# A change to a kernel

A Trainium2 kernel in raw Bass for eight cores. Each change is traced through the code before it is run; then its result is given, and at the end why.

## The inputs

From the reference program:

~~~python
kernel_name = 'mk_rec_standalone_d1_rec_r8_22a765'
~~~

The reference program's inputs, by name, type and shape, before any split over the cores:

~~~text
r_numeric_feats: float32 [1024, 13]
r_user_input: int32 [1024]
r_item_input: int32 [1024]
r_categorical_feats: int32 [1024, 26]
L0_rec_user_emb: float32 [12500, 64]
L0_rec_item_emb: float32 [12500, 64]
L0_rec_cat_tables: float32 [26, 1250, 64]
L0_rec_num_W: float32 [13, 64]
L0_rec_num_b: float32 [13, 64]
L0_rec_Wc: float32 [4, 2624, 2624]
L0_rec_bc: float32 [4, 2624]
L0_rec_W0: float32 [2624, 1024]
L0_rec_b0: float32 [1024]
L0_rec_Wh: float32 [3, 1024, 1024]
L0_rec_bh: float32 [3, 1024]
L0_rec_Wf: float32 [3648, 1]
L0_rec_bf: float32 [1]
~~~

## The kernel

This version passes the check below.

~~~python
import concourse.bass as bass
from concourse import mybir
from contextlib import ExitStack
from itertools import accumulate
P = 128
CORES = 8
BATCH = 1024
EMB, N_NUM, N_CAT, VOCAB, N_ROWS = 64, 13, 26, 1250, 12500
D = (2 + N_NUM + N_CAT) * EMB
MLP = 1024
NF = N_CAT + 2
FULL = D // P
HALF = D - FULL * P
HT = MLP // P
NUM0, CAT0 = 2 * EMB, (2 + N_NUM) * EMB
NUM_TILES = (CAT0 - NUM0 + P - 1) // P
L3_COLS = D + 2
SLOT = 2640
RAW, HEADS = 7, 4
BANK = 512
BLOCK = 32
FW_ROWS = P - 2
DENSE_BANK, TURN_BANK = 6, 7
CROSS = [438, 438, 436, 438, 438, 436]
CROSS_L3 = [512, 512, 352, 226, 512, 512]
N_CROSS = 6
XB = 438
LOOKED_UP = [0] + list(range(CAT0, D, P))
X0_GROUPS = [(0, 4), (4, 8), (8, 12), (12, 14)]
X_GROUPS = [(4 * q, 4 * q + 4) for q in range(5)] + [(20, 21)]
H_GROUPS = [(0, 4), (4, 8)]
N_GATHERS = [8, 8, 8, 4]
class Phase:
    def __init__(self, name, weight, source, chunks, bank0, tiles, col0=0, half=None, spans=(), closing=None,
                 cuts=None, loads=None, direct=()):
        self.name, self.weight, self.source, self.chunks, self.bank0 = name, weight, source, chunks, bank0
        self.cols, self.col0, self.tiles, self.half = sum(chunks), col0, tiles, half
        self.at = [sum(chunks[:c]) for c in range(len(chunks) + 1)]
        self.n_tiles, self.n_chunks = len(tiles), len(chunks)
        self.spans = [(0, len(chunks))] * (len(tiles) - len(spans)) + list(spans)
        self.closing = closing or {len(tiles) - 1}
        self.cuts, self.loads, self.direct = cuts or {}, loads or {}, direct
    def closes(self, t):
        return t in self.closing
    def width(self, t):
        if t == self.half:
            return self.at[self.n_chunks // 2]
        c0, c1 = self.spans[t]
        return self.at[c1] - self.at[c0]
    def cut(self, t, how):
        n, w = len(self.tiles[t]), self.width(t)
        if t not in how:
            return [(0, n * w)]
        if n > 1:
            return [(j * w, min(j + how[t], n) * w) for j in range(0, n, how[t])]
        ends = [self.at[c] for c in how[t]]
        return list(zip([0] + ends[:-1], ends))
    def pieces(self, t):
        return self.cut(t, self.cuts)
    def splits(self, t):
        return [] if t in self.direct else self.pieces(t)
    def transfers(self, t):
        return self.cut(t, self.loads)
def singles(rows, first=0):
    return [[(row, first + k)] for k, row in enumerate(rows)]
NUM_ROWS = list(range(NUM0, CAT0, P))
ALL_ROWS, H_ROWS = list(range(0, D, P)), list(range(0, MLP, P))
NUM_ORDER = singles(NUM_ROWS[:5]) + [[(NUM_ROWS[6], 6)], [(NUM_ROWS[5], 5)]]
X_ORDER = singles(ALL_ROWS[:19]) + [[(ALL_ROWS[20], 20)], [(ALL_ROWS[19], 19)]]
UP = singles(LOOKED_UP)
UP_FIVES = [[s for (s,) in UP[a:b]] for a, b in ((0, 5), (5, 10), (10, 14))]
H_FOURS = [[s for (s,) in singles(H_ROWS)[a:b]] for a, b in H_GROUPS]
NUM_PAIRS = [[(NUM_ROWS[k], k), (NUM_ROWS[k + 1], k + 1)] for k in (0, 2, 4)]
LAST = [s for (s,) in UP[6:]]
L3_BLOCKS = [(LAST[k:k + n], span) for span, sizes in (((0, 2), [2, 2, 2, 2]), ((4, 5), [4, 4]), ((5, 6), [4, 4]),
                                                       ((2, 3), [4, 4]), ((3, 4), [6, 2]))
             for k, n in zip(accumulate([0] + sizes), sizes)]
FULL_NUM = [(row, k) for k, row in enumerate(NUM_ROWS[:6])]
N3_BLOCKS = [(FULL_NUM[k:k + n], span) for n, span in ((3, (2, 4)), (2, (0, 2)), (2, (4, 6))) for k in range(0, 6, n)]
L3_CUTS = {**{t: 1 for t in range(6, 10)}, **{t: 2 for t in range(10, 16)}, 16: 3}
L3_LOADS = {t: 2 for t in range(12, 14)}
TWOS = [2, 4, 6]
PHASES = [
    Phase("NM", ("w0", 0), "num", [BANK, BANK], DENSE_BANK, NUM_PAIRS[:2] + [[(NUM_ROWS[6], 6)], NUM_PAIRS[2]], half=2),
    Phase("N0", ("wc", 0), "num", CROSS, 0, NUM_ORDER, half=5, cuts={6: TWOS}),
    Phase("L0", ("wc", 0), "x0", CROSS, 0, UP, cuts={13: TWOS}),
    Phase("Ma", ("w0", 0), "x0", [BANK], DENSE_BANK, UP_FIVES),
    Phase("Mb", ("w0", 0), "x0", [BANK], DENSE_BANK, UP_FIVES, col0=BANK),
    Phase("L1", ("wc", 1), "x1", CROSS, 0, X_ORDER, half=19, cuts={20: TWOS}),
    Phase("H0a", ("wh", 0), "h0", [BANK], DENSE_BANK, H_FOURS),
    Phase("H0b", ("wh", 0), "h0", [BANK], DENSE_BANK, H_FOURS, col0=BANK),
    Phase("L2", ("wc", 2), "x2", CROSS, 0, X_ORDER, half=19, cuts={20: TWOS}),
    Phase("H1a", ("wh", 1), "h1", [BANK], DENSE_BANK, H_FOURS),
    Phase("H1b", ("wh", 1), "h1", [BANK], DENSE_BANK, H_FOURS, col0=BANK),
    Phase("N3", ("w3t", 0), "num", CROSS_L3, 0, [[(NUM_ROWS[6], 6)]] + [slabs for slabs, _ in N3_BLOCKS], half=0,
          spans=[span for _, span in N3_BLOCKS], closing={2, 5, 8}, cuts={2: 1, 5: 1, 8: 1}),
    Phase("H2a", ("wh", 2), "h2", [BANK], DENSE_BANK, H_FOURS, cuts={0: 2, 1: 2}),
    Phase("H2b", ("wh", 2), "h2", [BANK], TURN_BANK, H_FOURS, col0=BANK, cuts={0: 2, 1: 2}),
    Phase("L3", ("w3t", 0), "y", CROSS_L3, 0, UP[:6] + [slabs for slabs, _ in L3_BLOCKS],
          spans=[span for _, span in L3_BLOCKS], closing={9, 11, 13, 15, 17},
          cuts={**{t: TWOS for t in range(6)}, **L3_CUTS}, loads=L3_LOADS, direct={17})]
DIRECT_AT = LAST[6][1]
PH = {ph.name: ph for ph in PHASES}
INSIDE = {("L1", 7): "Mb", ("L2", 7): "H0b", ("N3", 2): "H1b", ("N3", 6): "H2a", ("N3", 7): "H2b"}
ORDER = ["N0", "NM", "L0", "Ma", "L1", "H0a", "L2", "H1a", "N3", "L3"]
TILES = []
for _name in ORDER:
    for _t in range(PH[_name].n_tiles):
        if (_name, _t) in INSIDE:
            TILES += [(PH[INSIDE[(_name, _t)]], _k) for _k in range(PH[INSIDE[(_name, _t)]].n_tiles)]
        TILES.append((PH[_name], _t))
PIECES_BEFORE, PE_BEFORE, AT_STREAM = [0], [0], [0]
for _ph, _t in TILES:
    PIECES_BEFORE.append(PIECES_BEFORE[-1] + len(_ph.splits(_t)))
    PE_BEFORE.append(PE_BEFORE[-1] + (_ph.spans[_t][1] - _ph.spans[_t][0] if _ph.closes(_t) else 1))
    AT_STREAM.append(AT_STREAM[-1] + P * len(_ph.tiles[_t]) * _ph.width(_t))
IN_LOADS = [i for i, (_ph, _t) in enumerate(TILES) if len(_ph.transfers(_t)) > 1]
BIAS_ROW0, _row = {}, 0
for _name, _n in (("M", 8), ("L0", 21), ("L3", 21), ("L1", 21), ("L2", 21), ("H", 24), ("wf", 8)):
    BIAS_ROW0[_name] = _row
    _row += _n
N_BIAS_ROWS = _row
L1_AT, L2_AT, H_AT = 0, 32, 64
N_HB = 8
HB = {"H0a": 0, "H0b": 1, "H1a": 2, "H1b": 3, "H2a": 4, "H2b": 5, "wf": 6}
TURNS = {("N0", 6): [("x0", 0)], ("L0", 2): [("x0", 1)], ("L0", 5): [("x0", 2)], ("L0", 8): [("x0", 3)],
         ("Ma", 2): [("x1", 0)], ("L1", 1): [("x1", 1)], ("L1", 3): [("x1", 2)], ("L1", 5): [("x1", 3)],
         ("Mb", 0): [("x1", 4)], ("L1", 8): [("x1", 5)], ("L1", 10): [("h0", 0)], ("L1", 12): [("h0", 1)],
         ("L2", 0): [("x2", 0)], ("L2", 2): [("x2", 1)], ("L2", 4): [("x2", 2)], ("L2", 6): [("x2", 3)],
         ("H0b", 0): [("x2", 4)], ("L2", 8): [("x2", 5)], ("L2", 11): [("h1", 0)], ("L2", 13): [("h1", 1)],
         ("H1b", 1): [("h2", 0)], ("N3", 5): [("h2", 1)]}
PLACES = [(ph.name, t) for ph, t in TILES]
def later(at, n):
    return PLACES[PLACES.index(at) + n]
SPLIT_AFTER = {("N0", 6): 1, ("Ma", 2): 1, ("L1", 1): 1, ("L2", 0): 0, ("L2", 2): 1, ("N3", 5): 1}
SPLITS = {later(at, SPLIT_AFTER.get(at, 2)): groups for at, groups in TURNS.items()}
SPLITS.update({("L1", 15): [("y", 0)], ("L1", 17): [("y", 1)], ("L1", 19): [("y", 2)], ("L2", 9): [("y", 3)]})
IN_TURN = [g for ph, t in TILES for g in TURNS.get((ph.name, t), [])]
X_OUT = {("Ma", 2): "L0", ("L2", 0): "L1", ("N3", 0): "L2"}
X_KEPT, X_LATE = [3, 4, 5], {("L3", 3): 3, ("L3", 5): 4, ("L3", 6): 5}
X_DONE = {"L0": 0, "L1": N_CROSS, "L2": 2 * N_CROSS}
RELU_OUT = {("L1", 1): "Ma", ("L1", 8): "Mb", ("L2", 1): "H0a", ("L2", 8): "H0b", ("H1b", 0): "H1a", ("N3", 4): "H1b"}
RELU_NO = {"Ma": 1, "Mb": 2, "H0a": 3, "H0b": 4, "H1a": 5, "H1b": 6}
BANK_AFTER = {"Mb": 1, "H1b": 5, "H2a": 6}
LOGIT_OUT = {("N3", 7): [6], ("L3", 2): [7], ("L3", 11): [0], ("L3", 12): [1], ("L3", 13): [4]}
LOGIT_AT_END = [5, 2, 3]
DENSE_LOGIT = ("L3", 6)
FW_HEADS = {("NM", 1): ("N0", 0, 6), ("L0", 1): ("NM", 0, 2), ("N3", 5): ("N3", 2, 4), ("N3", 6): ("N3", 0, 2)}
FW_RESTS = {("NM", 2): ("N0", 0, 6), ("L0", 1): ("NM", 0, 2), ("N3", 5): ("N3", 2, 4), ("N3", 6): ("N3", 0, 2)}
FW_NO = {"N0": [1, 2, 3, 4, 5, 6], "NM": [7, 8], "N3": [11, 12, 9, 10, 13, 14]}
FW_PRODUCTS = {("L0", 13): [0, 1, 2, 3, 4, 5], ("N3", 8): [0, 1, 2, 3]}
FW_LAST = ("L3", 0), 2
NUM_PE, NUM_OUT = ("N0", 1), ("N0", 3)
BIAS_HEADS, BIAS_RESTS, V_SPLIT = ("N0", 0), ("N0", 0), ("N0", 2)
SCALE_F = ("L2", 16)
SPREAD_PE = {("L2", 12): 0, ("L2", 15): 1}
SPREAD_OUT = {("L2", 14): 0, ("L2", 17): 1}
ONES_X = ("N3", 1)
SP_BIAS_OUT, SP_FW_BIAS, SP_ROWS, SP_L3_BIAS = 12, 18, 20, 86
SMALL_AT, _col = {}, 0
for _name, _n in (("idx", NF), ("idx_c", 3 * NF), ("f", NUM_TILES * BLOCK), ("bias", P), ("ident", P), ("v", P),
                  ("marks", N_HB), ("wfc", len(LOOKED_UP)), ("f_wf", NUM_TILES)):
    SMALL_AT[_name] = (_col, _col + _n)
    _col += _n
SMALL_COLS = _col
def groups_of(kind):
    return X0_GROUPS if kind in ("x0", "y") else H_GROUPS if kind[0] == "h" else X_GROUPS
def group_holding(kind, pos):
    return [q for q, (a, b) in enumerate(groups_of(kind)) if a <= pos < b][0]
def chunk_reaching(pos):
    return [c for c in range(N_CROSS) if sum(CROSS[:c + 1]) >= min((pos + 1) * P, D)][0] + 1
def pe_after(i):
    return PE_BEFORE[i + 1]
def chunk_done(name, c):
    for i, (ph, t) in enumerate(TILES):
        if ph.name == name and ph.closes(t) and ph.spans[t][0] <= c < ph.spans[t][1]:
            return PE_BEFORE[i] + c - ph.spans[t][0] + 1
def build(nc, stream, table, small_in, fold, out):
    f32, f32r, i32 = mybir.dt.float32, mybir.dt.float32r, mybir.dt.int32
    ALU, ACT = mybir.AluOpType, mybir.ActivationFunctionType
    bias_dram = nc.dram_tensor("bias_parts", (2, N_BIAS_ROWS * P), f32, kind="Internal").ap()
    n_up = len(LOOKED_UP)
    with ExitStack() as ctx:
        def sb(name, shape, dt=f32):
            return ctx.enter_context(nc.sbuf_tensor(name, shape, dt))
        def sem(name):
            return ctx.enter_context(nc.semaphore(name))
        raw = sb("raw", [P, RAW, SLOT])
        w_lo = nc.alloc_sbuf_tensor_at("w_lo", [P, RAW, SLOT], f32r, offset=nc.sbuf_base - RAW * SLOT * 4)
        w_hi = sb("w_hi", [P, HEADS, SLOT], f32r)
        x0, x = sb("x0", [P, D]), sb("x", [P, D + HALF])
        h = sb("h", [P, MLP])
        st_hi = {"x0": sb("x0T_hi", [P, n_up, P], f32r), "x": sb("xT_hi", [P, FULL + 1, P], f32r),
                 "h": sb("hT_hi", [P, HT, P], f32r)}
        st_lo = {"x0": sb("x0T_lo", [P, n_up, P], f32r), "x": sb("xT_lo", [P, FULL + 1, P], f32r),
                 "h": sb("hT_lo", [P, HT, P], f32r)}
        small = sb("small", [P, SMALL_COLS])
        def part_of(name):
            return small[:, SMALL_AT[name][0]:SMALL_AT[name][1]]
        f_raw = part_of("f").rearrange("p (t c) -> p t c", c=BLOCK)
        f_blocks = sb("f_blocks", [P, NUM_TILES, 4, BLOCK], f32r)
        f_wf, v_raw, v = part_of("f_wf"), part_of("v"), sb("v", [P, P], f32r)
        fw_dense = st_hi["h"][:].rearrange("p t c -> p (t c)")
        fw_cross = st_hi["x"][:].rearrange("p t c -> p (t c)")
        wfh = sb("wfh", [P, MLP])
        y_tmp = wfh[:, 0:BANK]
        y_plain = sb("y_plain", [P, n_up - DIRECT_AT, P])
        wfc, ident = part_of("wfc"), part_of("ident")
        num_fold, feat = h[0:N_NUM + 1, 0:N_NUM * EMB], h[0:N_NUM + 1, N_NUM * EMB:N_NUM * EMB + P]
        bias, bias_hi, bias_lo = part_of("bias"), sb("bias_hi", [P, P], f32r), sb("bias_lo", [P, P], f32r)
        rows = sb("rows", [P, BANK], f32r)
        marks, sel = part_of("marks"), sb("sel", [P, N_HB, P], f32r)
        idx, idx_ok = part_of("idx").bitcast(i32), sb("idx_ok", [P, NF], i32)
        idx_c, idx_f = part_of("idx_c").rearrange("p (k n) -> p k n", k=3), sb("idx_f", [P, 3, NF])
        part, total, res = sb("part", [P, 8]), sb("total", [P, 1]), sb("res", [1, P])
        one, warm = sb("one", [1, 1]), sb("warm", [1, 1])
        ps = ctx.enter_context(nc.psum_tensor("ps", [P, 8, BANK], f32))
        s_small, s_fold, s_idx_ok = sem("s_small"), sem("s_fold"), sem("s_idx_ok")
        s_f_hi, s_f, s_f_scaled = sem("s_f_hi"), sem("s_f"), sem("s_f_scaled")
        s_v_hi, s_v = sem("s_v_hi"), sem("s_v")
        s_bias_split, s_bias_out = sem("s_bias_split"), sem("s_bias_out")
        s_fw_bias, s_l3_bias, s_rows = sem("s_fw_bias"), sem("s_l3_bias"), sem("s_rows")
        s_sel, s_one = sem("s_sel"), sem("s_one")
        s_spread, s_wfh = sem("s_spread"), sem("s_wfh")
        s_num_mm, s_num = sem("s_num_mm"), sem("s_num")
        s_gather = [sem(f"s_gather{q}") for q in range(len(N_GATHERS))]
        s_raw = [sem(f"s_raw{r}") for r in range(RAW)]
        s_load = {(i, n): sem(f"s_load{i}_{n}") for i in IN_LOADS
                  for n in range(len(TILES[i][0].transfers(TILES[i][1])))}
        s_hi, s_lo, s_pe = sem("s_hi"), sem("s_lo"), sem("s_pe")
        kinds = ("x0", "x1", "h0", "x2", "h1", "h2")
        s_turned = {k: sem(f"s_turned_{k}") for k in kinds}
        s_head = {k: sem(f"s_head_{k}") for k in kinds + ("y",)}
        s_rest = {k: sem(f"s_rest_{k}") for k in kinds + ("y",)}
        s_fw_hi, s_fw = sem("s_fw_hi"), sem("s_fw")
        s_x, s_x_kept, s_relu = sem("s_x"), sem("s_x_kept"), sem("s_relu")
        s_y_sum, s_y, s_y_kept = sem("s_y_sum"), sem("s_y"), sem("s_y_kept")
        s_part, s_total, s_logit, s_res, s_stored = sem("s_part"), sem("s_total"), sem("s_logit"), sem("s_res"), sem("s_stored")
        s_chain = sem("s_chain")
        block = ctx.enter_context(nc.Block())
        def slot(buf, i, a, b, where=slice(0, P)):
            return buf[where, i % buf.shape[1], a:b]
        def loaded(i, col):
            ph, t = TILES[i]
            if i in IN_LOADS:
                return s_load[(i, [n for n, (a, b) in enumerate(ph.transfers(t)) if a <= col < b][0])], 16
            return s_raw[i % RAW], 16 * len([j for j in range(i % RAW, i + 1, RAW) if j not in IN_LOADS])
        def stationary(kind):
            return "x0" if kind in ("x0", "y") else kind[0]
        @block.sync
        def _(sp):
            sp.dma_start(small[:], small_in).then_inc(s_small, 16)
            for i, (ph, t) in enumerate(TILES):
                if i == SP_BIAS_OUT:
                    sp.wait_ge(s_bias_split, 2)
                    for part_no, b in enumerate((bias_hi, bias_lo)):
                        sp.dma_start(bias_dram[part_no].rearrange("(p c) -> p c", c=P),
                                     b[0:N_BIAS_ROWS].bitcast(f32)).then_inc(s_bias_out, 16)
                if i == SP_FW_BIAS:
                    sp.wait_ge(s_bias_out, 32)
                    for name, fw, n in (("M", fw_dense, MLP), ("L0", fw_cross, D)):
                        r0 = BIAS_ROW0[name] * P
                        sp.dma_start(fw[FW_ROWS:P, 0:n].bitcast(f32), bias_dram[:, r0:r0 + n]).then_inc(s_fw_bias, 16)
                if i == SP_ROWS:
                    for name, p0, n, w in (("L1", L1_AT, N_CROSS, XB), ("L2", L2_AT, N_CROSS, XB), ("H", H_AT, N_HB, BANK)):
                        r0 = BIAS_ROW0[name] * P
                        for part_no in range(2):
                            sp.dma_start(rows[p0 + part_no * n:p0 + (part_no + 1) * n, 0:w].bitcast(f32),
                                         bias_dram[part_no, r0:r0 + n * w].rearrange("(c k) -> c k", k=w)
                                         ).then_inc(s_rows, 16)
                if i >= RAW:
                    sp.wait_ge(s_pe, pe_after(i - RAW))
                if i == SP_L3_BIAS:
                    r0 = BIAS_ROW0["L3"] * P
                    sp.dma_start(fw_cross[FW_ROWS:P, 0:L3_COLS].bitcast(f32), bias_dram[:, r0:r0 + L3_COLS]
                                 ).then_inc(s_l3_bias, 16)
                for a, b in ph.transfers(t):
                    src = stream[AT_STREAM[i] + P * a:AT_STREAM[i] + P * b].rearrange("(p c) -> p c", p=P)
                    sp.dma_start(slot(raw, i, a, b), src).then_inc(loaded(i, a)[0], 16)
            sp.wait_ge(s_res, 1)
            sp.dma_start(out.rearrange("p c -> c p"), res[:]).then_inc(s_stored, 16)
            sp.wait_ge(s_stored, 16)
        @block.gpsimd
        def _(pool):
            pool.wait_ge(s_idx_ok, 1)
            def gather(q, j, at):
                nc.gpsimd.indirect_dma_start(
                    out=x0[:, at:at + EMB], out_offset=None, in_=table,
                    in_offset=bass.IndirectOffsetOnAxis(ap=idx_ok[:, j:j + 1], axis=0)).then_inc(s_gather[q], 16)
            gather(0, N_CAT, 0)
            gather(0, N_CAT + 1, EMB)
            for j in range(N_CAT):
                gather((j + 2) // 8, j, CAT0 + j * EMB)
            pool.wait_ge(s_relu, RELU_NO["Mb"])
            for q, (a, b) in enumerate(X0_GROUPS):
                if q > 0:
                    pool.wait_ge(s_rest["y"], q)
                heads, rests = (s["x0"][:, a:b, :].rearrange("p t c -> p (t c)") for s in (st_hi, st_lo))
                nc.gpsimd.tensor_tensor(y_tmp[:, 0:(b - a) * P], heads, rests, ALU.add).then_inc(s_y_sum, 1)
                if b > DIRECT_AT:
                    first = max(a, DIRECT_AT)
                    pool.wait_ge(s_y, q + 1)
                    nc.gpsimd.tensor_copy(y_plain[:, first - DIRECT_AT:b - DIRECT_AT, :].rearrange("p t c -> p (t c)"),
                                          y_tmp[:, (first - a) * P:(b - a) * P]).then_inc(s_y_kept, 1)
        def fw_chunk(name, c):
            ph = PH[name]
            return ps[:, ph.bank0 + c, 0:ph.chunks[c]], (fw_dense if name == "NM" else fw_cross)[:, ph.at[c]:ph.at[c + 1]]
        @block.scalar
        def _(act):
            def f_heads():
                for b in (0, 2, 3):
                    ins = nc.scalar.copy(f_blocks[:, :, b, :], f_raw)
                ins.then_inc(s_f_hi, 1)
            def fw_heads(name, c0, c1):
                for c in range(c0, c1):
                    z, kept = fw_chunk(name, c)
                    act.wait_ge(s_pe, chunk_done(name, c))
                    nc.scalar.copy(kept[0:FW_ROWS], z[0:FW_ROWS]).then_inc(s_fw_hi, 1)
            def split_heads(kind, q):
                a, b = groups_of(kind)[q]
                if kind == "y":
                    z = y_tmp[:, 0:(b - a) * P]
                    act.wait_ge(s_y_sum, q + 1)
                    for j in range(b - a):
                        tile = z[:, j * P:(j + 1) * P]
                        ins = nc.scalar.activation(tile, tile, ACT.Copy, scale=wfc[:, a + j:a + j + 1])
                    ins.then_inc(s_y, 1)
                    act.wait_ge(s_y, q + 1)
                else:
                    z = ps[:, TURN_BANK, 0:(b - a) * P]
                    act.wait_ge(s_turned[kind], q + 1)
                nc.scalar.copy(st_hi[stationary(kind)][:, a:b, :].rearrange("p t c -> p (t c)"), z).then_inc(s_head[kind], 1)
            act.dma_start(h[0:N_NUM + 1, 0:N_NUM * EMB + P], fold).then_inc(s_fold, 16)
            act.wait_ge(s_one, 1)
            nc.scalar.activation(warm[:], one[:], ACT.Sigmoid)
            act.wait_ge(s_small, 16)
            f_heads()
            for i, (ph, t) in enumerate(TILES):
                at = (ph.name, t)
                if at == BIAS_HEADS:
                    nc.scalar.copy(bias_hi[0:N_BIAS_ROWS], bias[0:N_BIAS_ROWS]).then_inc(s_bias_split, 1)
                if at == V_SPLIT:
                    nc.scalar.copy(v[:], v_raw).then_inc(s_v_hi, 1)
                if at == NUM_OUT:
                    act.wait_ge(s_num_mm, 2)
                    nc.scalar.copy(x0[:, NUM0:NUM0 + 416], ps[:, DENSE_BANK, 0:416]).then_inc(s_num, 1)
                if at in FW_HEADS:
                    fw_heads(*FW_HEADS[at])
                if at in RELU_OUT:
                    name = RELU_OUT[at]
                    col0 = PH[name].col0
                    act.wait_ge(s_pe, chunk_done(name, 0))
                    nc.scalar.activation(h[:, col0:col0 + BANK], ps[:, DENSE_BANK, :], ACT.Relu).then_inc(s_relu, 1)
                if X_OUT.get(at) == "L2":
                    for c in X_KEPT:
                        a, b = PH["L2"].at[c:c + 2]
                        act.wait_ge(s_pe, chunk_done("L2", c))
                        nc.scalar.copy(x[:, a:b], ps[:, c, 0:b - a]).then_inc(s_x_kept, 1)
                for kind, q in SPLITS.get(at, []):
                    split_heads(kind, q)
                if at == SCALE_F:
                    act.wait_ge(s_f_scaled, 1)
                    f_heads()
                if at in SPREAD_OUT:
                    c = SPREAD_OUT[at]
                    act.wait_ge(s_rest["y"], len(X0_GROUPS))
                    act.wait_ge(s_y_kept, 1)
                    act.wait_ge(s_spread, c + 1)
                    nc.scalar.copy(wfh[:, c * BANK:(c + 1) * BANK], ps[:, DENSE_BANK, :]).then_inc(s_wfh, 1)
                if i >= HEADS:
                    act.wait_ge(s_pe, pe_after(i - HEADS))
                for n, (a, b) in enumerate(ph.splits(t)):
                    if (at, n) == FW_LAST:
                        fw_heads("N3", 4, 6)
                    act.wait_ge(*loaded(i, a))
                    nc.scalar.copy(slot(w_hi, i, a, b), slot(raw, i, a, b)).then_inc(s_hi, 1)
            act.wait_ge(s_logit, 1)
            nc.scalar.activation(res[:], ps[0:1, TURN_BANK, 0:P], ACT.Sigmoid).then_inc(s_res, 1)
        @block.vector
        def _(dve):
            n_chain = [0]
            def link(ins):
                n_chain[0] += 1
                ins.then_inc(s_chain, 1)
                dve.wait_ge(s_chain, n_chain[0])
            def f_rests(times):
                dve.wait_ge(s_f_hi, times)
                nc.vector.tensor_tensor(f_blocks[:, :, 1, :], f_raw, f_blocks[:, :, 0, :], ALU.subtract
                                        ).then_inc(s_f, 1)
            def split_rests(kind, q):
                a, b = groups_of(kind)[q]
                z = ps[:, TURN_BANK, 0:(b - a) * P] if kind != "y" else y_tmp[:, 0:(b - a) * P]
                heads, rests = (s[stationary(kind)][:, a:b, :].rearrange("p t c -> p (t c)") for s in (st_hi, st_lo))
                dve.wait_ge(s_head[kind], q + 1)
                nc.vector.tensor_tensor(rests, z, heads, ALU.subtract).then_inc(s_rest[kind], 1)
            def fw_rests(name, c0, c1):
                for c in range(c0, c1):
                    z, kept = fw_chunk(name, c)
                    block2 = slice(2 * BLOCK, 3 * BLOCK)
                    dve.wait_ge(s_fw_hi, FW_NO[name][c])
                    nc.vector.tensor_tensor(kept[block2], z[block2], kept[block2], ALU.subtract).then_inc(s_fw, 1)
            def x_read_out(layer, c):
                a, b = PH[layer].at[c], PH[layer].at[c + 1]
                z = ps[:, c, 0:b - a]
                dve.wait_ge(s_pe, chunk_done(layer, c))
                if layer == "L0":
                    dve.wait_ge(s_num, 2)
                if c == N_CROSS - 1 and layer != "L2":
                    nc.vector.scalar_tensor_tensor(x[:, D:D + HALF], z[:, b - a - HALF:], 1.0, x0[:, D - HALF:D],
                                                   ALU.add, ALU.mult)
                nc.vector.scalar_tensor_tensor(x[:, a:b], z, 1.0, x0[:, a:b], ALU.add, ALU.mult).then_inc(s_x, 1)
            def dense_logit(name):
                ph = PH[name]
                w = wfh[:, ph.col0:ph.col0 + BANK]
                k = N_CROSS + ph.col0 // BANK
                dve.wait_ge(s_wfh, 2)
                dve.wait_ge(s_pe, chunk_done(name, 0))
                nc.vector.scalar_tensor_tensor(w, ps[:, ph.bank0, :], 0.0, w, ALU.max, ALU.mult,
                                               accum_out=part[:, k:k + 1]).then_inc(s_part, 1)
            def cross_logit(c):
                ph = PH["L3"]
                a, b = ph.at[c], ph.at[c + 1]
                if c == 0:
                    dve.wait_ge(s_x, 3 * N_CROSS)
                dve.wait_ge(s_pe, chunk_done("L3", c))
                nc.vector.scalar_tensor_tensor(x[:, a:b], ps[:, c, 0:b - a], 1.0, x[:, a:b],
                                               ALU.mult, ALU.mult, accum_out=part[:, c:c + 1]).then_inc(s_part, 1)
            nc.vector.memset(one[:], 1.0).then_inc(s_one, 1)
            dve.wait_ge(s_small, 16)
            size, top, base = (idx_c[:, k] for k in range(3))
            n, wrap, at_row = (idx_f[:, k] for k in range(3))
            link(nc.vector.tensor_copy(n, idx))
            link(nc.vector.scalar_tensor_tensor(wrap, n, 0.0, size, ALU.is_lt, ALU.mult))
            link(nc.vector.tensor_tensor(at_row, n, wrap, ALU.add))
            link(nc.vector.scalar_tensor_tensor(n, at_row, 0.0, top, ALU.max, ALU.min))
            nc.vector.tensor_tensor(idx_ok[:], n, base, ALU.add).then_inc(s_idx_ok, 1)
            f_rests(1)
            for i, (ph, t) in enumerate(TILES):
                at = (ph.name, t)
                if at == BIAS_RESTS:
                    dve.wait_ge(s_bias_split, 1)
                    nc.vector.tensor_tensor(bias_lo[0:N_BIAS_ROWS], bias[0:N_BIAS_ROWS], bias_hi[0:N_BIAS_ROWS],
                                            ALU.subtract).then_inc(s_bias_split, 1)
                    nc.vector.tensor_copy(sel[:], marks.unsqueeze(2).to_broadcast([P, N_HB, P])).then_inc(s_sel, 1)
                if at == V_SPLIT:
                    dve.wait_ge(s_v_hi, 1)
                    v_rest = v[3 * BLOCK:FW_ROWS]
                    nc.vector.tensor_tensor(v_rest, v_raw[3 * BLOCK:FW_ROWS], v_rest, ALU.subtract).then_inc(s_v, 1)
                if at == NUM_OUT:
                    dve.wait_ge(s_num_mm, 2)
                    nc.vector.tensor_copy(x0[:, NUM0 + 416:CAT0], ps[:, TURN_BANK, 0:416]).then_inc(s_num, 1)
                if at in FW_RESTS:
                    fw_rests(*FW_RESTS[at])
                if at in X_OUT:
                    for c in range(N_CROSS if X_OUT[at] != "L2" else X_KEPT[0]):
                        x_read_out(X_OUT[at], c)
                if at in X_LATE:
                    a, b = PH["L2"].at[X_LATE[at]:X_LATE[at] + 2]
                    dve.wait_ge(s_x_kept, len(X_KEPT))
                    nc.vector.scalar_tensor_tensor(x[:, a:b], x[:, a:b], 1.0, x0[:, a:b], ALU.add, ALU.mult).then_inc(s_x, 1)
                for kind, q in SPLITS.get(at, []):
                    split_rests(kind, q)
                if at == SCALE_F:
                    nc.vector.tensor_tensor(f_raw, f_raw, f_wf.unsqueeze(2).to_broadcast(
                        [P, NUM_TILES, BLOCK]), ALU.mult).then_inc(s_f_scaled, 1)
                    f_rests(2)
                if at == ONES_X:
                    nc.vector.memset(x[:, D:L3_COLS], 1.0)
                for c in LOGIT_OUT.get(at, []):
                    if c >= N_CROSS:
                        dense_logit("H2a" if c == N_CROSS else "H2b")
                    else:
                        cross_logit(c)
                for n, (a, b) in enumerate(ph.splits(t)):
                    if (at, n) == FW_LAST:
                        fw_rests("N3", 4, 6)
                    dve.wait_ge(s_hi, PIECES_BEFORE[i] + n + 1)
                    nc.vector.tensor_tensor(slot(w_lo, i, a, b), slot(raw, i, a, b), slot(w_hi, i, a, b),
                                            ALU.subtract).then_inc(s_lo, 1)
            for c in LOGIT_AT_END:
                cross_logit(c)
            dve.wait_ge(s_part, 8)
            nc.vector.tensor_reduce(total[:], part[:, 0:N_CROSS], mybir.AxisListType.X, ALU.add).then_inc(s_total, 1)
        @block.tensor
        def _(pe):
            def transposes(kind, q):
                a, b = groups_of(kind)[q]
                before = IN_TURN.index((kind, q)) - 1
                if before < 0:
                    pe.wait_ge(s_num, 2)
                    pe.wait_ge(s_small, 16)
                elif (kind, q) == ("x0", 1):
                    pe.wait_ge(s_fw, FW_NO["NM"][1])
                else:
                    pe.wait_ge(s_rest[IN_TURN[before][0]], IN_TURN[before][1] + 1)
                if kind == "x0":
                    pe.wait_ge(s_gather[q], 16 * N_GATHERS[q])
                elif kind[0] == "x":
                    pe.wait_ge(s_x, X_DONE["L0" if kind == "x1" else "L1"] + chunk_reaching(b - 1))
                else:
                    pe.wait_ge(s_relu, 2 * int(kind[1]) + q + 1)
                src = {"x0": x0, "x1": x, "x2": x}.get(kind, h)
                for j, pos in enumerate(range(a, b)):
                    col = LOOKED_UP[pos] if kind == "x0" else pos * P
                    mm = nc.tensor.transpose(ps[:, TURN_BANK, j * P:(j + 1) * P], src[:, col:col + P], ident)
                mm.then_inc(s_turned[kind], 1)
            def bias_rows(ph, c, p0, n, mark, start):
                k = slice(p0, p0 + 2 * n)
                w = ph.chunks[c]
                return nc.tensor.matmul(ps[:, ph.bank0 + c, 0:w], sel[k, mark, :], rows[k, 0:w], start=start, stop=False,
                                        skip_group_check=not start)
            def fw_products(name, some):
                ph = PH[name]
                pe.wait_ge(s_v, 1)
                if name == "L0":
                    pe.wait_ge(s_fw_bias, 32)
                else:
                    pe.wait_ge(s_l3_bias, 16)
                for c in some:
                    if name == "L3":
                        pe.wait_ge(s_fw, FW_NO["N3"][c])
                    nc.tensor.matmul(ps[:, c, 0:ph.chunks[c]], v[:], fw_cross[:, ph.at[c]:ph.at[c + 1]],
                                     start=name == "L3", stop=False)
            def operands(ph):
                if ph.source == "num":
                    return f_blocks[:].rearrange("p t b c -> p t (b c)"), None
                return st_hi[stationary(ph.source)], st_lo[stationary(ph.source)]
            def chunks_of(ph, t):
                if t == ph.half:
                    middle = ph.n_chunks // 2
                    return [c for pair in zip(range(middle), range(middle, ph.n_chunks)) for c in pair]
                return list(range(*ph.spans[t]))
            def slabs_of(ph, t):
                return [(pos, j * ph.width(t) - ph.at[ph.spans[t][0]]) for j, (_, pos) in enumerate(ph.tiles[t])]
            def in_second_half(ph, t, c):
                return t == ph.half and c >= ph.n_chunks // 2
            def product(i, c, st, pos, moving, off, start=False, stop=False):
                ph, t = TILES[i]
                a, n = off + ph.at[c], ph.chunks[c]
                where = slice(0, P)
                if t == ph.half:
                    where = slice(HALF, P) if in_second_half(ph, t, c) else slice(0, HALF)
                    a -= ph.at[ph.n_chunks // 2] if in_second_half(ph, t, c) else 0
                return nc.tensor.matmul(ps[:, ph.bank0 + c, 0:n], st[where, pos, :], moving[where, a:a + n],
                                        start=start, stop=stop, skip_group_check=ph.name in ("L1", "L2"))
            def piece_with(i, c, off):
                ph, t = TILES[i]
                a = off + ph.at[c] - (ph.at[ph.n_chunks // 2] if in_second_half(ph, t, c) else 0)
                return PIECES_BEFORE[i] + 1 + [n for n, (_, b) in enumerate(ph.pieces(t)) if a < b][0]
            def chunks_in_piece(i, n):
                ph, t = TILES[i]
                return [c for c in chunks_of(ph, t) if piece_with(i, c, 0) == PIECES_BEFORE[i] + n + 1]
            def head_products(i, j, some):
                ph, t = TILES[i]
                pos, off = slabs_of(ph, t)[j]
                for st in [st for st in operands(ph) if st is not None]:
                    for c in some:
                        pe.wait_ge(s_hi, piece_with(i, c, off))
                        product(i, c, st, pos, w_hi[:, i % HEADS], off)
            def rest_products_of(i, j, some, ends):
                ph, t = TILES[i]
                pos, off = slabs_of(ph, t)[j]
                for c in some:
                    pe.wait_ge(s_lo, piece_with(i, c, off))
                    mm = product(i, c, operands(ph)[0], pos, w_lo[:, i % RAW], off, stop=ends)
                    if ends:
                        mm.then_inc(s_pe, 1)
                return mm
            def rest_products(i):
                ph, t = TILES[i]
                hi = operands(ph)[0]
                slabs = slabs_of(ph, t)
                for j, (pos, off) in enumerate(slabs):
                    for c in chunks_of(ph, t):
                        pe.wait_ge(s_lo, piece_with(i, c, off))
                        mm = product(i, c, hi, pos, w_lo[:, i % RAW], off, stop=ph.closes(t) and j == len(slabs) - 1)
                mm.then_inc(s_pe, 1)
            for i, (ph, t) in enumerate(TILES):
                at = (ph.name, t)
                if at == NUM_PE:
                    pe.wait_ge(s_fold, 16)
                    for c in range(2):
                        nc.tensor.matmul(ps[:, DENSE_BANK + c, 0:416], feat, num_fold[:, c * 416:(c + 1) * 416],
                                         start=True, stop=True).then_inc(s_num_mm, 1)
                for kind, q in TURNS.get(at, []):
                    transposes(kind, q)
                if at == DENSE_LOGIT:
                    pe.wait_ge(s_part, 2)
                    for k in (N_CROSS, N_CROSS + 1):
                        nc.tensor.matmul(ps[0:1, TURN_BANK, 0:P], part[:, k:k + 1], ident, start=(k == N_CROSS), stop=False)
                if at in SPREAD_PE:
                    c = SPREAD_PE[at]
                    pe.wait_ge(s_relu, RELU_NO["H0b"])
                    if c > 0:
                        pe.wait_ge(s_wfh, c)
                    k = slice(H_AT, H_AT + 2 * N_HB)
                    nc.tensor.matmul(ps[:, DENSE_BANK, :], sel[k, HB["wf"] + c, :], rows[k], start=True, stop=True
                                     ).then_inc(s_spread, 1)
                num = ph.source == "num"
                hi, lo = operands(ph)
                heads = w_hi[:, i % HEADS]
                opens = t == 0
                chunks, slabs = chunks_of(ph, t), slabs_of(ph, t)
                first = opens
                if opens and ph.name in ("L1", "L2"):
                    pe.wait_ge(s_sel, 1)
                    pe.wait_ge(s_rows, 96)
                    for c in range(N_CROSS):
                        pe.wait_ge(s_x, X_DONE["L0" if ph.name == "L1" else "L1"] + c + 1)
                        bias_rows(ph, c, L1_AT if ph.name == "L1" else L2_AT, N_CROSS, c, False)
                    first = False
                if opens and ph.source[0] == "h":
                    pe.wait_ge(s_sel, 1)
                    pe.wait_ge(s_rows, 96)
                    if ph.name == "H0a":
                        pe.wait_ge(s_relu, RELU_NO["Mb"])
                    elif ph.name == "H0b":
                        pe.wait_ge(s_relu, RELU_NO["H0a"])
                    elif ph.name == "H1a":
                        pe.wait_ge(s_wfh, 2)
                    elif ph.name == "H2b":
                        pe.wait_ge(s_rest["h2"], len(H_GROUPS))
                    else:
                        pe.wait_ge(s_relu, BANK_AFTER[ph.name])
                    bias_rows(ph, 0, H_AT, N_HB, HB[ph.name], True)
                    first = False
                if opens and ph.name == "NM":
                    pe.wait_ge(s_num, 2)
                    pe.wait_ge(s_rest["x0"], 1)
                if opens and ph.name in ("Ma", "Mb"):
                    pe.wait_ge(s_v, 1)
                    pe.wait_ge(s_fw_bias, 32)
                    if ph.name == "Ma":
                        pe.wait_ge(s_fw, FW_NO["NM"][1])
                    if ph.name == "Mb":
                        pe.wait_ge(s_relu, BANK_AFTER["Mb"])
                    nc.tensor.matmul(ps[:, DENSE_BANK, :], v[:], fw_dense[:, ph.col0:ph.col0 + BANK], start=True, stop=False)
                    first = False
                if at in FW_PRODUCTS:
                    fw_products("L0" if ph.name == "L0" else "L3", FW_PRODUCTS[at])
                if opens and ph.name == "L3":
                    first = False
                if num:
                    pe.wait_ge(s_f, 2 if ph.name == "N3" else 1)
                else:
                    pe.wait_ge(s_rest[ph.source], max(group_holding(ph.source, pos) for pos, _ in slabs) + 1)
                if t in ph.direct:
                    pe.wait_ge(s_y_kept, 1)
                    for j, (pos, off) in enumerate(slabs):
                        for c in chunks:
                            a, n = off + ph.at[c], ph.chunks[c]
                            pe.wait_ge(*loaded(i, off + ph.at[ph.spans[t][0]]))
                            mm = nc.tensor.matmul(ps[:, c, 0:n], y_plain[:, pos - DIRECT_AT, :], raw[:, i % RAW, a:a + n],
                                                  start=False, stop=False)
                    mm.then_inc(s_pe, 1)
                    for j in range(len(ph.tiles[t - 1])):
                        rest_products_of(i - 1, j, chunks, j == len(ph.tiles[t - 1]) - 1)
                    continue
                if t + 1 in ph.direct:
                    for j in range(len(slabs)):
                        head_products(i, j, chunks)
                    continue
                if len(slabs) > 1 and len(ph.pieces(t)) > 1:
                    for j in range(len(slabs)):
                        head_products(i, j, chunks)
                        if j > 0:
                            rest_products_of(i, j - 1, chunks, False)
                    mm = rest_products_of(i, len(slabs) - 1, chunks, ph.closes(t))
                    if not ph.closes(t):
                        mm.then_inc(s_pe, 1)
                    continue
                if ph.closes(t) and ph.n_chunks > 1:
                    for c in chunks:
                        for j, (pos, off) in enumerate(slabs):
                            pe.wait_ge(s_lo, piece_with(i, c, off))
                            product(i, c, hi, pos, heads, off)
                            if lo is not None:
                                product(i, c, lo, pos, heads, off)
                            mm = product(i, c, hi, pos, w_lo[:, i % RAW], off, stop=(j == len(slabs) - 1))
                        mm.then_inc(s_pe, 1)
                    continue
                if len(ph.pieces(t)) > 1:
                    in_piece = [chunks_in_piece(i, n) for n in range(len(ph.pieces(t)))]
                    for n, some in enumerate(in_piece):
                        if (at, n) == FW_LAST:
                            fw_products("L3", [4, 5])
                        head_products(i, 0, some)
                        if n > 0:
                            rest_products_of(i, 0, in_piece[n - 1], False)
                    rest_products_of(i, 0, in_piece[-1], False).then_inc(s_pe, 1)
                    continue
                for j, (pos, off) in enumerate(slabs):
                    for c in chunks:
                        pe.wait_ge(s_hi, piece_with(i, c, off))
                        if first and j == 0 and ph.name == "L0":
                            pe.wait_ge(s_fw, FW_NO["N0"][c])
                        if first and j == 0 and ph.name == "N3":
                            if c in X_KEPT:
                                pe.wait_ge(s_x_kept, c - X_KEPT[0] + 1)
                            else:
                                pe.wait_ge(s_x, X_DONE["L2"] + c + 1)
                        product(i, c, hi, pos, heads, off, start=(first and j == 0))
                    if lo is not None:
                        for c in chunks:
                            product(i, c, lo, pos, heads, off)
                rest_products(i)
            pe.wait_ge(s_total, 1)
            nc.tensor.matmul(ps[0:1, TURN_BANK, 0:P], total[:], ident, start=False, stop=True).then_inc(s_logit, 1)
def kernel(**inputs):
    import numpy as np
    import concourse.bacc as bacc
    from concourse.bass_utils import run_bass_kernel_spmd as run
    v = {k.replace("L0_rec_", "").replace("r_", "", 1) if k.startswith("r_") else k.replace("L0_rec_", ""):
         np.asarray(a) for k, a in inputs.items()}
    f4 = np.float32
    wf = v["Wf"][:, 0]
    w3t = np.zeros((1, D, L3_COLS), f4)
    w3t[0, :, :D] = v["Wc"][3].T
    w3t[0, :, D] = v["bc"][3]
    weights = {"wc": v["Wc"], "w0": v["W0"][None], "wh": v["Wh"], "w3t": w3t}
    blocks = []
    for ph, t in TILES:
        w = weights[ph.weight[0]][ph.weight[1]]
        c0, c1 = ph.spans[t]
        if t == ph.half:
            row = ph.tiles[t][0][0]
            split = ph.at[ph.n_chunks // 2]
            tile = np.zeros((P, split), f4)
            tile[:HALF] = w[row:row + HALF, ph.col0:ph.col0 + split]
            tile[HALF:, :ph.cols - split] = w[row:row + HALF, ph.col0 + split:ph.col0 + ph.cols]
        else:
            tile = np.concatenate([w[row:row + P, ph.col0 + ph.at[c0]:ph.col0 + ph.at[c1]] for row, _ in ph.tiles[t]],
                                  axis=1)
        blocks += [tile[:, a:b].reshape(-1) for a, b in ph.transfers(t)]
    stream = np.concatenate(blocks)
    bias = np.zeros((N_BIAS_ROWS, P), f4)
    def place(name, b, shift=0):
        at = BIAS_ROW0[name] * P + shift
        bias.reshape(-1)[at:at + b.size] = b
    place("M", v["b0"])
    place("L0", v["bc"][0])
    place("L3", np.concatenate([wf[:D], v["bf"]]))
    at = PH["L1"].at
    for name, k in (("L1", 1), ("L2", 2)):
        for c in range(N_CROSS):
            place(name, v["bc"][k][at[c]:at[c + 1]], c * XB)
    place("H", v["bh"].reshape(-1))
    place("wf", wf[D:])
    marks = np.zeros((P, N_HB), f4)
    for p0, n in ((L1_AT, N_CROSS), (L2_AT, N_CROSS), (H_AT, N_HB)):
        for k in range(2 * n):
            marks[p0 + k, k % n] = 1
    fold = np.zeros((N_NUM + 1, N_NUM * EMB), f4)
    for j in range(N_NUM):
        fold[j, j * EMB:(j + 1) * EMB] = v["num_W"][j]
    fold[N_NUM] = v["num_b"].reshape(-1)
    feats = np.concatenate([v["numeric_feats"].T, np.ones((1, BATCH), f4)])
    v_in = np.zeros((4, BLOCK, BATCH), f4)
    v_in[:, :N_NUM + 1] = feats
    v_in = v_in.reshape(P, BATCH)
    v_in[FW_ROWS:] = 1
    n_rows = N_NUM * EMB
    f_in, f_scale = np.zeros((NUM_TILES * P, BLOCK), f4), np.ones(NUM_TILES * P, f4)
    for j in range(N_NUM):
        f_in[j * EMB:(j + 1) * EMB, j] = v["num_W"][j]
    f_in[:n_rows, N_NUM] = v["num_b"].reshape(-1)
    f_scale[:n_rows] = wf[NUM0:CAT0]
    f_in[n_rows:], f_scale[n_rows:] = f_in[n_rows - HALF:n_rows], f_scale[n_rows - HALF:n_rows]
    f_in = f_in.reshape(NUM_TILES, P, BLOCK).transpose(1, 0, 2).reshape(P, NUM_TILES * BLOCK)
    f_scale = f_scale.reshape(NUM_TILES, P).T
    idx = np.concatenate([v["categorical_feats"], v["user_input"][:, None], v["item_input"][:, None]], axis=1)
    size = np.array([VOCAB] * N_CAT + [N_ROWS] * 2, f4)
    base = np.array([VOCAB * j for j in range(N_CAT)] + [N_CAT * VOCAB, N_CAT * VOCAB + N_ROWS], f4)
    idx_cst = np.ascontiguousarray(np.broadcast_to(np.stack([size, size - 1, base]), (P, 3, NF)))
    table = np.concatenate([v["cat_tables"].reshape(-1, EMB), v["user_emb"], v["item_emb"]])
    wf_col = np.stack([wf[r:r + P] for r in LOOKED_UP], axis=1)
    bias_cols = np.zeros((P, P), f4)
    bias_cols[:N_BIAS_ROWS] = bias
    fixed = {"idx_c": idx_cst.reshape(P, 3 * NF), "f": f_in, "bias": bias_cols, "ident": np.eye(P, dtype=f4),
             "marks": marks, "wfc": wf_col, "f_wf": f_scale}
    maps = []
    for core in range(CORES):
        mine = slice(core * P, (core + 1) * P)
        small = np.zeros((P, SMALL_COLS), f4)
        own = {"idx": np.ascontiguousarray(idx[mine].astype(np.int32)).view(f4), "v": v_in[:, mine]}
        for name, a in {**fixed, **own}.items():
            small[:, SMALL_AT[name][0]:SMALL_AT[name][1]] = a
        maps.append({"stream": stream, "table": np.ascontiguousarray(table), "small_in": small,
                     "fold": np.concatenate([fold, feats[:, mine]], axis=1)})
    nc = bacc.Bacc("TRN2", target_bir_lowering=False, num_devices=CORES)
    aps = [nc.dram_tensor(k, a.shape, mybir.dt.from_np(a.dtype), kind="ExternalInput").ap()
           for k, a in maps[0].items()]
    o = nc.dram_tensor("prob", (P, 1), mybir.dt.float32, kind="ExternalOutput").ap()
    build(nc, *aps, o)
    r = run(nc, maps, core_ids=list(range(CORES)))
    return np.concatenate([r.results[core]["prob"] for core in range(CORES)], axis=0)
~~~

## The check

Each version is built for the chip and then run in the instruction-level simulator with its race detector on. The run must end, and the outputs must be finite and agree with the reference within bounds. A version can fail by a data race, a semaphore race, a deadlock, NaN or inf, wrong values, a read of memory that it has not written, or a refusal by the build. The simulator fills memory that was never written with NaN and refuses most reads of bytes that still belong to an earlier tile.

## Change 1, to the kernel above

~~~diff
--- before.py
+++ after.py
@@ -73,11 +73,11 @@
 NUM_PAIRS = [[(NUM_ROWS[k], k), (NUM_ROWS[k + 1], k + 1)] for k in (0, 2, 4)]
 LAST = [s for (s,) in UP[6:]]
 L3_BLOCKS = [(LAST[k:k + n], span) for span, sizes in (((0, 2), [2, 2, 2, 2]), ((4, 5), [4, 4]), ((5, 6), [4, 4]),
-                                                       ((2, 3), [4, 4]), ((3, 4), [6, 2]))
+                                                       ((2, 3), [4, 4]), ((3, 4), [5, 3]))
              for k, n in zip(accumulate([0] + sizes), sizes)]
 FULL_NUM = [(row, k) for k, row in enumerate(NUM_ROWS[:6])]
 N3_BLOCKS = [(FULL_NUM[k:k + n], span) for n, span in ((3, (2, 4)), (2, (0, 2)), (2, (4, 6))) for k in range(0, 6, n)]
-L3_CUTS = {**{t: 1 for t in range(6, 10)}, **{t: 2 for t in range(10, 16)}, 16: 3}
+L3_CUTS = {**{t: 1 for t in range(6, 10)}, **{t: 2 for t in range(10, 16)}, 16: 5}
 L3_LOADS = {t: 2 for t in range(12, 14)}
 TWOS = [2, 4, 6]
 PHASES = [
@@ -98,8 +98,9 @@
     Phase("H2b", ("wh", 2), "h2", [BANK], TURN_BANK, H_FOURS, col0=BANK, cuts={0: 2, 1: 2}),
     Phase("L3", ("w3t", 0), "y", CROSS_L3, 0, UP[:6] + [slabs for slabs, _ in L3_BLOCKS],
           spans=[span for _, span in L3_BLOCKS], closing={9, 11, 13, 15, 17},
-          cuts={**{t: TWOS for t in range(6)}, **L3_CUTS}, loads=L3_LOADS, direct={17})]
-DIRECT_AT = LAST[6][1]
+          cuts={**{t: TWOS for t in range(6)}, **L3_CUTS}, loads=L3_LOADS, direct={16, 17})]
+DIRECT_AT = LAST[0][1]
+N_KEPT = len([b for _, b in X0_GROUPS if b > DIRECT_AT])
 PH = {ph.name: ph for ph in PHASES}
 INSIDE = {("L1", 7): "Mb", ("L2", 7): "H0b", ("N3", 2): "H1b", ("N3", 6): "H2a", ("N3", 7): "H2b"}
 ORDER = ["N0", "NM", "L0", "Ma", "L1", "H0a", "L2", "H1a", "N3", "L3"]
@@ -364,7 +365,7 @@
                 if at in SPREAD_OUT:
                     c = SPREAD_OUT[at]
                     act.wait_ge(s_rest["y"], len(X0_GROUPS))
-                    act.wait_ge(s_y_kept, 1)
+                    act.wait_ge(s_y_kept, N_KEPT)
                     act.wait_ge(s_spread, c + 1)
                     nc.scalar.copy(wfh[:, c * BANK:(c + 1) * BANK], ps[:, DENSE_BANK, :]).then_inc(s_wfh, 1)
                 if i >= HEADS:
@@ -645,20 +646,14 @@
                 else:
                     pe.wait_ge(s_rest[ph.source], max(group_holding(ph.source, pos) for pos, _ in slabs) + 1)
                 if t in ph.direct:
-                    pe.wait_ge(s_y_kept, 1)
+                    pe.wait_ge(s_y_kept, N_KEPT)
                     for j, (pos, off) in enumerate(slabs):
                         for c in chunks:
                             a, n = off + ph.at[c], ph.chunks[c]
                             pe.wait_ge(*loaded(i, off + ph.at[ph.spans[t][0]]))
                             mm = nc.tensor.matmul(ps[:, c, 0:n], y_plain[:, pos - DIRECT_AT, :], raw[:, i % RAW, a:a + n],
-                                                  start=False, stop=False)
+                                                  start=False, stop=ph.closes(t) and j == len(slabs) - 1)
                     mm.then_inc(s_pe, 1)
-                    for j in range(len(ph.tiles[t - 1])):
-                        rest_products_of(i - 1, j, chunks, j == len(ph.tiles[t - 1]) - 1)
-                    continue
-                if t + 1 in ph.direct:
-                    for j in range(len(slabs)):
-                        head_products(i, j, chunks)
                     continue
                 if len(slabs) > 1 and len(ph.pieces(t)) > 1:
                     for j in range(len(slabs)):
~~~

### Trace

1. The diff, hunk by hunk.
 - `L3_BLOCKS`: span (3, 4) goes from `[6, 2]` to `[5, 3]`, so L3 tiles 16 and 17 hold 5 and 3 slabs. `L3_CUTS[16]` goes from 3 to 5.
 - `direct={16, 17}`; `DIRECT_AT = LAST[0][1]`; the new `N_KEPT` counts groups. This alters `y_plain`'s size, the Pool copies, and `splits(16)`.
 - ACT, before writing `wfh`: the `s_y_kept` wait goes from 1 to `N_KEPT`.
 - PE direct branch: waits `N_KEPT`, has a computed `stop`, and no longer runs the previous tile's rest products. The `t + 1 in ph.direct` branch is gone. Bank 3 and `s_pe` are touched.

2. Constants. `UP` has 14 entries at positions 0..13. `LAST = UP[6:]`, so `DIRECT_AT` = 6. The ends in `X0_GROUPS` are 4, 8, 12 and 14; three exceed 6, so `N_KEPT` = 3. Tile 16 takes positions 6..10 and tile 17 takes 11..13. Chunk 3 has 226 columns, so the tiles are 1130 and 678 columns wide, within `SLOT` 2640. The `y_plain` indices are 0..4 and 5..7 of 8.

3. Space: `y_plain` grows from 1024 to 4096 bytes per partition. Does everything still fit?
 - `raw` is 73920 (`w_lo` is placed over it), `w_hi` 42240, `x0` 10496, `x` 10752, `h` 4096: 141504.
 - The heads and rests are 2 × (7168 + 10752 + 4096) = 44032: 185536.
 - `small` has 749 columns, 2996; `f_blocks` 3584; `v` 512; `wfh` 4096; `y_plain` 4096: 200820.
 - The bias pair is 1024, `rows` 2048, `sel` 4096, `idx_ok` 112, `idx_f` 336, and `part`, `total`, `res`, `one`, `warm` 556: 208992.
 The Trainium skill's SBUF page gives about 208 KiB usable after the descriptor scratch, or 212992 bytes. About 4000 remain, and rounding the small tensors costs a few hundred at most. It fits.

4. Who writes `y_plain`? Pool runs `if b > DIRECT_AT:` with `first = max(a, DIRECT_AT)`.
 - q=0: b=4, no copy.
 - q=1: first=6, destination 0:2, source `y_tmp[:, 256:512]`, after `s_y` ≥ 2.
 - q=2: first=8, destination 2:6, source 0:512, after `s_y` ≥ 3.
 - q=3: first=12, destination 6:8, source 0:256, after `s_y` ≥ 4.
 All eight tiles are written once. ACT increments `s_y` on the last of its in-place scalings, so the copies take scaled y, as the direct product needs.

5. New neighbours on Pool: does the q=1 copy's read of `y_tmp` collide with the q=2 `tensor_tensor` that rewrites it? Between them stands `pool.wait_ge(s_rest["y"], q)`, which follows DVE's and ACT's reads but not this copy, and nothing waits on `s_y_kept` there. Both instructions are on Pool. The skill's GPSIMD page says that consecutive Pool instructions are no barrier between different Q7 cores, but that core k serves the same 16 partitions of every instruction and starts N+1 only after finishing its share of N. The copy reads and the sum writes the same partitions, so each core finishes reading its share before it overwrites those bytes. The page's stale case needs a read of partitions written by another core, which is absent. The queue order covers this read-then-write pair; a detector that demanded an explicit wait even here would be the one remaining exposure. The q=2 to q=3 pair has the same form.

6. Other engines on `y_tmp`. ACT's in-place scaling for q=2 waits `s_y_sum` ≥ 3. That increment comes from Pool's q=2 sum, which each core runs after its share of the q=1 copy, so the old bytes are no longer needed. DVE's `split_rests` only reads `y_tmp` beside the copy, and two reads do not conflict. ACT's later `wfh` write overlaps `y_tmp`; it waits `s_y_kept` ≥ 3, the last copy. A wait of 1 would now have been met by q=1's copy; the changed count excludes that.

7. Can the waits lock? `s_y_kept` reaches 3 after `s_y` = 4, which ACT supplies at ("L2", 9) in program order. The ACT wait for 3 is at ("L2", 14), after that. Pool's q=1 copy needs `s_y` ≥ 2 from ("L1", 17), which needs `s_y_sum` ≥ 2, issued before the copy. No cycle. Only Pool increments `s_y_kept`, and 3 is its total, so a single set of increments meets the wait.

8. Splits. `splits(16)` is now `[]`, so `PIECES_BEFORE` does not grow for tiles 16 and 17. ACT and DVE both iterate over `ph.splits(t)`, so neither issues a piece there. PE asks for no `s_hi` or `s_lo` in the direct branch. Tile 15 keeps two pieces of two slabs and still takes the interleaved branch; its next-tile test was false before too.

9. `s_pe` counts. `PE_BEFORE` adds 1 for tile 16 (not closing) and 1 for tile 17 (closing, one chunk). The new branch gives one `mm.then_inc(s_pe, 1)` in each. Formerly tile 16's heads gave none and tile 17 gave two. Was the removed `rest_products_of(i - 1, ...)` still needed? It completed tile 16's split product, which no longer exists: tile 16 now multiplies plain weights by plain y in full. `chunk_done("L3", 3)` is `PE_BEFORE[i]` + 1 for tile 17, the final increment.

10. Operand reads. For tile 16, `off = j * 226 - ph.at[3]`, so `a` is 0, 226, 452, 678, 904, the last read ending at 1130. Tile 17 reads 0, 226, 452, ending at 678. `IN_LOADS` holds only tiles 12 and 13, so `loaded` returns the slot's `s_raw` count including this tile's DMA. No ACT or DVE write touches these raw slots after the load, and SP issued the load after `pe_after(i - RAW)`. The host packs from `ph.tiles` and `ph.transfers`, so the 5/3 packing matches.

11. PSUM bank 3. `start` was set in `fw_products` for L3, tiles 0..5 add, then 16 and 17 add with `start=False`. `stop` is false throughout tile 16 and for j = 0, 1 of tile 17, true at j = 2. DVE's `cross_logit(3)` waits for that matmul's increment; `cross_logit(2)` and `cross_logit(5)` read other banks. Both operands are fp32, 128 × 128 by 128 × 226, within one bank. Every position 6..13 is counted once for chunk 3, so the sum stays complete.

12. Weighing. Space, counts, data coverage and the accumulation group all close. The riskiest new access is Pool's rewriting of `y_tmp` straight after its own copy, closed by each Q7 core's in-order work on its own partitions; the second is the wider `y_plain`, closed by the `N_KEPT` wait of 3. The forecast is a pass, with some risk left on the first.

Verdict before the run: it passes the check (chance of passing: 74 in 100).

### Result

The version failed with a data race.

~~~text
RaceCondition: Single-core race (core 0)
WRITE(wfh) without proper synchronization with prior op READ(wfh) which is Pool instruction #36, but this WRITE is only synchronized with Pool instructions through #35.
Prior Instruction I-381 :  PL TensorCopy wait:S[s_y]>=2 out=[dt.float32@y_plain_set:[[1024, 128], [1, 256]]] in=[dt.float32@wfh_set+256:[[1024, 128], [1, 256]]]  update:S[s_y_kept]++1
Current Instruction I-383 :  PL TensorTensor wait:S[s_rest_y]>=2 out=[dt.float32@wfh_set:[[1024, 128], [1, 512]]] in=[dt.float32r@x0T_hi_set+1024:[[1792, 128], [1, 512]], dt.float32r@x0T_lo_set+1024:[[1792, 128], [1, 512]]] op=AluOpType.add  update:S[s_y_sum]++1
~~~

## Trying a fix

Step 5 named this pair: Pool's copy I-381 (`s_y` >= 2, q=1) reads wfh from column 256, and sum I-383 (`s_rest_y` >= 2, q=2) rewrites it, synchronized through #35 only, not #36. Queue order does not suffice; each copy's `s_y_kept` count must be awaited before the next sum.

~~~diff
--- before.py
+++ after.py
@@ -303,5 +303,6 @@
                     pool.wait_ge(s_y, q + 1)
                     nc.gpsimd.tensor_copy(y_plain[:, first - DIRECT_AT:b - DIRECT_AT, :].rearrange("p t c -> p (t c)"),
-                                          y_tmp[:, (first - a) * P:(b - a) * P]).then_inc(s_y_kept, 1)
+                                              y_tmp[:, (first - a) * P:(b - a) * P]).then_inc(s_y_kept, 1)
+                    pool.wait_ge(s_y_kept, len([e for _, e in X0_GROUPS[:q + 1] if e > DIRECT_AT]))
         def fw_chunk(name, c):
             ph = PH[name]
~~~

The waits are for 1, 2 and 3 after the copies of q=1, 2 and 3, so both later sums follow the reads they overwrite. Only these copies raise `s_y_kept`, and each needs just an `s_y` count that ACT gives without the new wait, so no cycle arises. ACT and PE still wait for `N_KEPT` = 3, and no space is added. The remaining risk is a fault hidden in the direct products of tiles 16 and 17, which seems small. Chance of passing: 91 in 100.

The patched version passed the check.

The run confirms that waiting on `s_y_kept` before the q=2 and q=3 sums cures the race; the patched version was not run on a chip. The third wait, for 3, has no later sum to guard. "ACT gives without the new wait" is false for `s_y` 3 and 4: their sums follow the new waits, still without a cycle. The patch gives up overlap between a copy and the next sum.

## Why change 1 failed

The check's rule, in this case: a Pool write needs a wait or an explicit drain that covers the earlier Pool read of the same bytes. With `DIRECT_AT` 12, only the last group copied, so no sum followed a copy.

On a chip, both operands start at partition 0, so the same Q7 core serves the same 16 partitions. The GPSIMD page says it starts the next instruction after finishing its share. So the objection is likely the checker's only; not run.

The trace in hindsight. Step 5 saw that "nothing waits on `s_y_kept` there", then closed the pair: "The queue order covers this read-then-write pair". It took per-core order on the same partitions as enough, and set aside, as a remaining exposure, a detector that demands an explicit wait. The check is the detector's, and this kernel elsewhere orders reuse by completion semaphores: DVE's `link` waits after each instruction it is given, and the printed Pool loop had no such wait after a copy. Reading `if b > DIRECT_AT` for q=1 beside the next sum showed the gap.

Step 6 also used the cores' order: ACT's wait for `s_y_sum` ≥ 3 follows the q=2 sum, which did not wait for the copy. In the patched version that sum waits for the copy. Step 12 repeats the closure. The space total of 208992 bytes and the count of 3 recount correctly.

To carry over. When a change makes a Pool instruction read a buffer that a later Pool instruction rewrites, look between them for a wait or an explicit drain that covers the reader's completion, such as a wait on its own semaphore. The detector does not take Pool queue order in its place, nor a wait on another engine's reader that was not itself ordered after the Pool read.
